# A change to a kernel

A Trainium2 kernel in raw Bass. Each change is traced through the code before it is run; then its result is given, and at the end why.

## The kernel

This version passes the check below. Parts that the changes do not touch are left out, as marked.

~~~python
from contextlib import ExitStack
import numpy as np
import concourse.bass as bass
from concourse import mybir
F32 = mybir.dt.float32
BF16 = mybir.dt.bfloat16
U32 = mybir.dt.uint32
I32 = mybir.dt.int32
ALU = mybir.AluOpType
ACT = mybir.ActivationFunctionType
AX = mybir.AxisListType.X
T = 2048
# ... lines 13 to 21 stand in the diff
GONE = -3.3e38
CAP = 10.0
SHRINK = 0.9
HU = 176 * 8
class Ev:
    every = []
    def __init__(self, nc, ctx, name, names, step=1):
        self.sem = ctx.enter_context(nc.semaphore(name))
# ... lines 30 to 33 left out
    def __call__(self, name):
        assert self.names[self.k % len(self.names)] == name, (name, self.names, self.k)
        self.k += 1
        return self.sem, self.step
    def at(self, name, c):
        return self.sem, self.step * (len(self.names) * c + self.place[name])
    def total(self):
        return self.sem, self.step * self.k
class Once:
    def __init__(self, engine):
        self.engine, self.seen = engine, {}
    def wait_ge(self, sem, val):
        if self.seen.get(id(sem), 0) < val:
            self.seen[id(sem)] = val
            self.engine.wait_ge(sem, val)
class Banks:
    def __init__(self, banks):
        self.banks, self.until, self.n, self.of = banks, [()] * len(banks), 0, {}
    def take(self, key, *until):
        k = self.n % len(self.banks)
        self.n += 1
        old, self.until[k] = self.until[k], until
        self.of[key] = self.banks[k]
        return self.banks[k], old
class Stage:
    pass
def fill(slots, n):
    k = 0
    for _ in slots:
        k += 1
        yield
    assert k <= n, (k, n)
    for _ in range(n - k):
# ... lines 67 to 74 stand in the diff
        _program(nc, t, ctx)
def _program(nc, t, ctx):
    made = [0]
    def sb(shape, dt=F32):
        made[0] += 1
        return ctx.enter_context(nc.sbuf_tensor(f"sb{made[0]}", shape, dt))
    def two(shape, dt=F32):
        return [sb(shape, dt), sb(shape, dt)]
    def one(shape, dt=F32):
        return [sb(shape, dt)] * 2
# ... lines 85 to 92 stand in the diff
    NC_ = t["cst"].shape[1]
    cst = sb([128, NC_])
    off = [0]
    def cpart(n):
        o = off[0]
        off[0] += n
# ... lines 99 to 104 stand in the diff
    w1p, w2p, wcm, b12, bcm = sb([128, 256]), sb([128, 128]), sb([128, 6]), sb([128, 2]), sb([128, 3])
    wsi, wso, wex, wga, gb = sb([128, 512]), sb([128, 128]), sb([128, 1024]), sb([128, 8]), sb([1, 8])
    lqkv, lwo = sb([128, 384]), sb([128, 128])
    rqk, rvx, rof = sb([128, 256]), sb([128, 1024]), sb([128, 1024])
# ... lines 109 to 123 left out
    wsem = {g: ctx.enter_context(nc.semaphore(f"w_{g}")) for g in [*groups, "cst", "bf"]}
    wval = {**{g: 16 * len(v) for g, v in groups.items()}, "cst": 16, "bf": 16 * 5}
    def loaded(g):
        return wsem[g], wval[g]
# ... lines 128 to 134 stand in the diff
    flg, fl = sb([128, 2 * NT]), sb([128, 2])
    FV, FP = ev("flag_V", ["sum", "is"]), ev("flag_P", ["sum"])
    def norm(s, src, xt_done, tile=lambda c: c % NT):
        s.st, s.xn, s.xt, s.src, s.xt_done = two([128, 16]), one([128, 128]), one([128, 128]), src, xt_done
        s.tile = tile
    f = Stage()
# ... lines 141 to 162 stand in the diff
    o_.G = ev("out_G", ["u0", "u1", "m0", "a0", "b0", "c0", "m1", "a1", "b1", "c1", "cl"])
    o_.P2, o_.A2 = ev("out_P2", ["T", "mm"]), ev("out_A2", ["oT", "x"])
    o_.dT, o_.pu, o_.pm, o_.oo = one([128, 128]), two([128, 512]), two([128, 512]), one([128, 256])
    Sh = sb([128, 1024])
    sl = Stage()
    sl.S, sl.V = ev("slow_S", ["q", "k", "v", "out", "back"], 16), ev("slow_V", ["o"])
    a_ = Stage()
    a_.name = "ffn0"
    a_.P = ev("ffn0_P", LN_P + ["gt", "in", "tn", "bc0", "bc1", "mm"])
    a_.A = ev("ffn0_A", LN_A + ["lg", "th", "ab", "ex", "sT", "x"])
    a_.V = ev("ffn0_V", LN_V + ["mx", "g1", "g2", "rc", "m", "ix", "cp", "a", "b", "s1", "s2", "hw0", "hw1"])
    a_.G = ev("ffn0_G", LN_G + ["ng", "p", "ad"])
# ... lines 175 to 185 left out
    p_ = Stage()
    p_.name = "pal"
    p_.P = ev("pal_P", LN_P + ["ip", "rT", "t0", "t1", "t2", "t3", "gm", "h0", "h1", "k0", "k1", "z"]
              + [f"acc{k}" for k in range(8)] + ["mm"])
    p_.A = ev("pal_A", LN_A + ["b", "q0", "q1", "it", "pt", "t0", "t1", "t2", "t3", "h0", "h1", "k0", "k1", "th",
                               "ex", "ab", "rl", "c", "x"])
    p_.V = ev("pal_V", LN_V + ["lg", "m1", "x1", "mr", "m2", "x2", "i1", "fi", "cl", "z", "mx", "rc"])
    p_.G = ev("pal_G", LN_G + ["g1", "ga", "gb", "gc", "gd", "r", "n1", "n2", "k0", "k1", "d1", "d2", "ng", "f1", "f2",
                               "u1", "wk", "u4"] + [f"pr{k}" for k in range(8)])
    p_.lP, p_.lA = ev("pal_lP", ["l"]), ev("pal_lA", ["l"])
    p_.V0, p_.G0 = ev("pal_V0", ["i", "z"]), ev("pal_G0", ["d"])
    def logit(e, c, j):
        return e.sem, j + 1 + 40 * (c // NT) + sum(i // 4 + 1 for i in range(c % NT))
    p_.cs, p_.tab, p_.dsc = ev("pal_cs", ["cs"], 16), ev("pal_tab", ["tab"], 16), ev("pal_dsc", ["dsc"], 16)
    p_.rel, p_.gat = ev("pal_rel", ["rel"] * 4, 16), ev("pal_gat", ["gat"] * 15, 16)
    norm(p_, lambda c: a_.A.at("x", f2(c)), lambda c: p_.P.at("ip", c))
    PhT, LG, GA = sb([128, T]), sb([128, T]), sb([128, 15, 128])
    PT = sb([128, 128 * 16 + 16])
    hats = sb([128, 2, 15, 16])
    p_.bb, p_.r, p_.h, p_.n, p_.it = sb([128, 512]), one([128, 256]), one([128, 256]), two([128, 16]), one([128, 128])
# ... lines 206 to 211 stand in the diff
    l_.A = ev("lin_A", LN_A + ["v1", "v2", "vv", "ex", "s0", "s1", "s2", "yT", "x"])
    l_.G = ev("lin_G", LN_G + ["one", "q", "u0", "u1", "u2", "m0", "m1", "m2", "r", "y"])
    l_.V = ev("lin_V", LN_V + ["r0", "r1", "r2", "rc"])
    norm(l_, lambda c: a_.A.at("x", f4(c)), lambda c: l_.P.at("in", c))
    l_.q, l_.S, l_.y, l_.ea = one([128, 400]), sb([128, 1152]), one([128, 432]), o_.pu[0]
# ... lines 217 to 219 left out
    b_.P = ev("ffn1_P", LN_P + ["gt", "tn", "u0", "b0", "u1", "b1", "u2", "b2", "sh", "mm"])
    b_.A = ev("ffn1_A", LN_A + ["xb", "th", "sT", "r0", "r1", "h0", "r2", "h1", "s1", "s2", "h2", "x"])
    b_.V = ev("ffn1_V", LN_V + ["m", "ix", "cp", "a", "b", "s1", "s2", "v0", "v1", "v2"])
    b_.G = ev("ffn1_G", LN_G + ["b", "p", "ad", "g1", "g2"])
# ... lines 224 to 234 left out
    d_.P = ev("dec_P", LN_P + ["qk", "cw", "v0", "v1", "mm"])
    d_.A = ev("dec_A", LN_A + ["qk", "t", "l", "x"])
    d_.V = ev("dec_V", LN_V + ["p0", "p1"] + [f"s{k}" for k in range(8)])
    d_.G = ev("dec_G", LN_G + ["l1", "l2", "c0", "q0", "c1", "q1"])
# ... lines 239 to 241 left out
    end = ev("out", ["x"], 16)
    def chain(stages):
        def of(c):
# ... lines 245 to 261 stand in the diff
                if n < NT:
                    scan(n, k, 0)
                    ahead += [g for at, g in later if at == k]
                ahead = [g for g in ahead if next(g, 0) is None]
                live = [g for g in live if next(g, 0) is None]
                if n < NT:
                    scan(n, k, 1)
                elif not live:
                    break
            n += 1
# ... lines 272 to 280 left out
    def _(e):
        w = Once(e)
        def bank(key, *until):
            b, old = bk.take(key, *until)
            for sem, val in old:
                w.wait_ge(sem, val)
            return b
        def norm(s, c):
# ... lines 289 to 292 left out
            w.wait_ge(*loaded("cst"))
            w.wait_ge(*s.A.at("xn", c))
            e.transpose(b[:, 0:128], s.xn[c % 2][:, :], ident).then_inc(*s.P("T"))
            yield
        def front(c):
            yield from norm(f, c)
            b = bank(("front", "qkv", c), f.A.at("pv", c))
            w.wait_ge(*loaded("front"))
            w.wait_ge(*f.A.at("xt", c))
            e.matmul(b[:, 0:384], f.xt[c % 2][:, :], wq[:, :], start=True, stop=False)
            e.matmul(b[:, 0:384], ones[0:1, :], bq[:, :], start=False, stop=True).then_inc(*f.P("qkv"))
            yield
            if c >= NT:
                return
# ... lines 307 to 313 stand in the diff
            e.transpose(b[:, 128:256], f.pv[c % 2][:, :], ident).then_inc(*f.P2("kv"))
            yield
        def gram(c):
            for j in range(4):
                yield
                b = bank(("gram", j, c), (g_.A.sem, 4 * c + j + 1))
                w.wait_ge(*loaded("cst"))
                w.wait_ge(g_.G.sem, 4 * c + j + 1)
# ... lines 322 to 356 stand in the diff
                    b = bank(("out", h, c), o_.A.at(f"Sh{h}", c))
                    w.wait_ge(*o_.G.at(f"u{h}", c))
                    w.wait_ge(*o_.A.at(f"Sh{h}", c - 1))
# ... lines 360 to 366 left out
            else:
                w.wait_ge(*sl.S.at("back", c - NT))
            b = bank(("out", "T", c), o_.A2.at("oT", c))
            e.transpose(b[:, 0:128], o_.oo[c % 2][:, 0:128], ident).then_inc(*o_.P2("T"))
            yield
            b = bank(("out", "mm", c), o_.A2.at("x", c))
            w.wait_ge(*loaded("out"))
            w.wait_ge(*x_in(c))
            w.wait_ge(*o_.A2.at("oT", c))
            e.matmul(b[:, 0:128], o_.oo[c % 2][:, 128:256], woT[:, :], start=True, stop=False)
            e.matmul(b[:, 0:128], ones[0:1, :], bo[:, :], start=False, stop=False)
            e.matmul(b[:, 0:128], ident, X[:, i, :], start=False, stop=True).then_inc(*o_.P2("mm"))
            yield
        def turn(s, c):
            b = bank((s.name, "tn", c), s.A.at("sT", c))
            w.wait_ge(*loaded("bf"))
# ... lines 383 to 385 left out
        def ffn0(s, number):
            def of(tile_c):
# ... lines 388 to 390 left out
                w.wait_ge(*loaded("ffn0"))
# ... lines 392 to 394 left out
                e.matmul(b[:, 0:8], ones[0:1, :], gb[:, :], start=False, stop=True).then_inc(*s.P("gt"))
# ... lines 396 to 420 left out
                e.matmul(b[:, 0:128], ident, X[:, s.tile(c), :], start=False, stop=True).then_inc(*s.P("mm"))
                yield
            return of
        def pal_(c):
# ... lines 425 to 482 left out
            for p in range(2):
                w.wait_ge(*p_.A.at(f"k{p}", c))
                hv = p_.H2[p][:, :].rearrange("p (c k) -> p c k", k=16)
                for q in range(2):
                    rows = slice(64 * p + 32 * q, 64 * p + 32 * q + 32)
# ... lines 488 to 586 left out
                e.matmul(b[:, 0:128], ident, X[:, s.tile(c), :], start=False, stop=True).then_inc(*s.P("mm"))
                yield
            return of
        def dec_(c):
# ... lines 591 to 619 left out
            x.then_inc(*d_.P("mm"))
# ... lines 621 to 624 left out
        w.wait_ge(*loaded("pal"))
        e.matmul(b[:, 0:128], pal[:, 0:128], wo2[:, :], start=True, stop=True)
        e.matmul(b[:, 128:256], pal[:, 128:256], wo2[:, :], start=True, stop=True).then_inc(*PP("pw"))
# ... lines 628 to 630 left out
        e.matmul(b[0:1, 0:1], fl[:, 0:1], ones[:, 0:1], start=True, stop=True).then_inc(*FP("sum"))
# ... lines 632 to 635 left out
    def _(e):
# ... lines 637 to 648 left out
        def front(c):
            yield from norm(f, c)
            yield
            ss = f.ss[c % 2]
            w.wait_ge(*f.G.at("z", c - 2))
            w.wait_ge(*f.A.at("sq", c))
            e.tensor_reduce(ss[:, 0:32], f.sq[:, :].rearrange("p (h d) -> p h d", d=8), AX, ALU.add).then_inc(*f.V("ss"))
            yield
            yield
# ... lines 658 to 697 stand in the diff
                ins.then_inc(loop, 1)
                e.wait_ge(loop, 1)
# ... lines 700 to 723 left out
            e.tensor_copy(sm[:, 19:20], sm[:, 18:19]).then_inc(*sl.V("o"))
# ... lines 725 to 728 left out
        def pick(s, c, key, val):
# ... lines 730 to 736 left out
            w.wait_ge(*loaded("cst"))
# ... lines 738 to 880 left out
        def dec_(c):
# ... lines 882 to 886 left out
            for h in range(2):
                if c < NT - 1:
                    w.wait_ge(*p_.P.at("k1", c + 1))
                w.wait_ge(*d_.A.at("qk", c))
                w.wait_ge(*d_.P.at(f"v{h}", c))
                e.tensor_tensor(d_.pv[h][:, :].rearrange("p (f t) -> p f t", f=4),
                                bk.of["dec", "v", h, c][:, :].rearrange("p (f t) -> p f t", f=4),
                                qk[:, 128:256].unsqueeze(1).to_broadcast([128, 4, 128]), ALU.mult).then_inc(*d_.V(f"p{h}"))
# ... lines 895 to 899 left out
            for k in range(8):
# ... lines 901 to 903 left out
                                     ALU.mult, ALU.add).then_inc(*d_.V(f"s{k}"))
                if k % 2:
# ... lines 906 to 913 stand in the diff
        w.wait_ge(*loaded("pal"))
        fast(front, gram, tile, scan)
# ... lines 916 to 920 left out
        e.tensor_scalar(flag[:, :], bk.of["flag"][0:1, 0:1], 0.0, None, ALU.is_gt).then_inc(*FV("is"))
# ... lines 922 to 925 left out
    def _(e):
        w = Once(e)
        def norm(s, c):
# ... lines 929 to 932 left out
            w.wait_ge(*s.P.at("T", c - 1))
            w.wait_ge(*s.G.at("ln", c))
            e.activation(xn[:, :], X[:, s.tile(c), :], ACT.Identity, bias=st[:, 11:12],
                         scale=st[:, 9:10]).then_inc(*s.A("xn"))
            yield
            w.wait_ge(*s.xt_done(c - 1))
            w.wait_ge(*s.P.at("T", c))
            e.activation(xt[:, :], bk.of[s.name, "T", c][:, 0:128], ACT.Copy).then_inc(*s.A("xt"))
            yield
        def add(s_P, s_A, key, c, i):
            w.wait_ge(*s_P.at("mm", c))
            e.activation(X[:, i, :], bk.of[key][:, 0:128], ACT.Copy).then_inc(*s_A("x"))
        def front(c):
            kq, ss = KQ[c % 4], f.ss[c % 2]
            yield from norm(f, c)
            b = bk.of["front", "qkv", c]
            w.wait_ge(*f.V.at("ss", c - 1))
# ... lines 950 to 956 stand in the diff
            e.activation(kq[:, :], b[:, 0:256], ACT.Copy).then_inc(*f.A("kq"))
            w.wait_ge(*f.P2.at("kv", min(c - 2, NT - 1)))
            e.activation(f.pv[c % 2][:, :], b[:, 256:384], ACT.Copy).then_inc(*f.A("pv"))
            yield
            yield
            w.wait_ge(*f.G.at("mx", c))
            e.activation(ss[:, 0:32], ss[:, 32:64], ACT.Sqrt).then_inc(*f.A("rt"))
            yield
            yield
# ... lines 966 to 1001 stand in the diff
                    at = slice(512 * h, 512 * h + 512)
                    w.wait_ge(*o_.G.at(f"m{h}", c - 1))
                    w.wait_ge(*o_.P.at(f"s{h}", c))
                    e.activation(Sh[:, at], bk.of["out", h, c][:, :], ACT.Copy).then_inc(*o_.A(f"Sh{h}"))
                    w.wait_ge(*o_.G.at(f"c{h}", c - 1))
                    w.wait_ge(*o_.A.at(f"Sh{h}", c))
                    e.activation(o_.pm[h][:, :], Sh[:, at], ACT.Square).then_inc(*o_.A(f"sq{h}"))
                    w.wait_ge(*PG.at("n100", 0))
# ... lines 1010 to 1014 left out
            w.wait_ge(*o_.P2.at("mm", c - 1))
            w.wait_ge(*o_.P2.at("T", c))
            e.activation(oo[:, 128:256], bk.of["out", "T", c][:, 0:128], ACT.Copy,
                         scale=-1.0 if c < NT else 1.0).then_inc(*o_.A2("oT"))
# ... lines 1019 to 1021 left out
        def ffn0(s, number):
            def of(tile_c):
# ... lines 1024 to 1029 left out
                e.activation(t[:, 68:76], bk.of[s.name, "gt", c][:, 0:8], ACT.Copy).then_inc(*s.A("lg"))
                w.wait_ge(*s.V.at("g2", c - 1))
                w.wait_ge(*s.P.at("in", c))
                e.activation(s.th[:, :].rearrange("p (u t) -> p u t", u=2), b3[:, :, 0, :], ACT.Tanh,
                             scale=0.5).then_inc(*s.A("th"))
                e.activation(s.ab[:, :], bk.of[s.name, "in", c][:, :], ACT.Copy).then_inc(*s.A("ab"))
# ... lines 1036 to 1047 left out
                add(s.P, s.A, (s.name, "mm", c), c, s.tile(c))
                yield
            return of
        def turn(s, c):
# ... lines 1052 to 1169 left out
        def ffn1(s, number):
            def of(tile_c):
# ... lines 1172 to 1185 left out
                for k, m in enumerate((512, 512, 384)):
# ... lines 1187 to 1189 left out
                    e.activation(s.r[k][:, 0:m], bk.of[s.name, "u", k, c][:, 0:m], ACT.Relu).then_inc(*s.A(f"r{k}"))
# ... lines 1191 to 1193 left out
                w.wait_ge(*s.P.at("mm", c - 1))
# ... lines 1195 to 1197 left out
                e.activation(sh[:, 0:128], bk.of[s.name, "sh", c][:, 0:128], ACT.Relu).then_inc(*s.A("s1"))
                e.activation(sh[0:48, 128:256], bk.of[s.name, "sh", c][0:48, 128:256], ACT.Relu).then_inc(*s.A("s2"))
# ... lines 1200 to 1202 left out
                add(s.P, s.A, (s.name, "mm", c), c, s.tile(c))
                yield
            return of
        def square(s, c, k):
            m = (512, 512, 384)[k]
            w.wait_ge(*s.P.at("mm", c - 1))
            w.wait_ge(*s.V.at(f"v{k}", c))
            e.activation(s.h[c % 2][:, 512 * k:512 * k + m], s.r[k][:, 0:m], ACT.Square).then_inc(*s.A(f"h{k}"))
        def dec_(c):
            yield from norm(d_, c)
            b = bk.of["dec", "qk", c]
            w.wait_ge(*d_.G.at("q1", c - 1))
            w.wait_ge(*d_.P.at("qk", c))
            e.activation(d_.qk[c % 2][:, :], b[:, 0:256], ACT.Copy).then_inc(*d_.A("qk"))
# ... lines 1217 to 1219 left out
            w.wait_ge(*PG.at("hb", 0))
            w.wait_ge(*d_.V.at("s7", c - 1))
            w.wait_ge(*d_.P.at("cw", c))
            e.activation(d_.l[c % 2][:, 0:128], bk.of["dec", "cw", c][:, 0:128], ACT.Tanh, bias=hb2[:, :],
                         scale=0.5).then_inc(*d_.A("l"))
# ... lines 1225 to 1230 left out
                      (ffn1(b_, f6), N_FFN1), (dec_, N_DEC), (ffn1(b_, f8), N_FFN1)])
        w.wait_ge(*PP.at("pw", 0))
        e.activation(palWo[:, :], bk.of["prep"][:, 0:256], ACT.Copy).then_inc(*PA("pw"))
# ... lines 1234 to 1240 stand in the diff
    @block.gpsimd
    def _(e):
        w = Once(e)
        def norm(s, c):
# ... lines 1245 to 1248 left out
            w.wait_ge(*loaded("cst"))
# ... lines 1250 to 1258 left out
        def front(c):
            kq, ss = KQ[c % 4], f.ss[c % 2]
            yield from norm(f, c)
            yield
            w.wait_ge(*f.V.at("ss", c))
            e.tensor_scalar(ss[:, 32:64], ss[:, 0:32], 1e-24, None, ALU.max).then_inc(*f.G("mx"))
            yield
            yield
            w.wait_ge(*f.V.at("rc", c))
            e.tensor_tensor(ss[:, 0:32], ss[:, 64:96], ss[:, 64:96], ALU.mult).then_inc(*f.G("q2"))
            w.wait_ge(*f.G.at("q2", c))
            e.tensor_tensor(ss[:, 0:32], ss[:, 0:32], ss[:, 32:64], ALU.mult).then_inc(*f.G("h2"))
            w.wait_ge(*f.G.at("h2", c))
            e.tensor_scalar(ss[:, 0:32], ss[:, 0:32], -0.5, 1.5, ALU.mult, ALU.add).then_inc(*f.G("h"))
            w.wait_ge(*f.G.at("h", c))
            e.tensor_tensor(ss[:, 64:96], ss[:, 64:96], ss[:, 0:32], ALU.mult).then_inc(*f.G("rs"))
            kv = kq[:, :].rearrange("p (h d) -> p h d", d=8)
            w.wait_ge(*f.A.at("kq", c))
            w.wait_ge(*f.G.at("rs", c))
# ... lines 1278 to 1298 stand in the diff
            if c >= NT:
                return
            kq, dT, oo = KQ[c % 4], o_.dT[c % 2], o_.oo[c % 2]
            yield
            w.wait_ge(*f.A2.at("kn", c))
            w.wait_ge(*o_.A.at("dT", c))
# ... lines 1305 to 1314 left out
            for h in range(2):
# ... lines 1316 to 1327 left out
                w.wait_ge(*o_.P2.at("T", c - 1))
# ... lines 1329 to 1383 left out
            e.tensor_scalar(h[:, 0:128], r[:, 0:128], nr[:, 4:5], 1.0, ALU.mult, ALU.mult).then_inc(*p_.G("k0"))
            e.tensor_scalar(h[:, 128:256], r[:, 128:256], nr[:, 5:6], 1.0, ALU.mult, ALU.mult).then_inc(*p_.G("k1"))
# ... lines 1386 to 1509 left out
        def dec_(c):
# ... lines 1511 to 1514 left out
            w.wait_ge(*PG.at("b2", 0))
# ... lines 1516 to 1536 left out
        e.dma_start(identb[:, :], t["cst"][:, 0:128]).then_inc(wsem["bf"], 16)
# ... lines 1538 to 1540 left out
        w.wait_ge(*loaded("dec"))
        e.tensor_scalar(hb2[:, :], cb2[:, :], 0.5, None, ALU.mult).then_inc(*PG("hb"))
        w.wait_ge(*PA.at("bt", 0))
        e.tensor_scalar(bse[:, 1:2], bse[:, 0:1], 0.05, 0.05, ALU.mult, ALU.add).then_inc(*PG("b1"))
        e.tensor_scalar(bse[:, 2:3], bse[:, 0:1], 0.55, 0.55, ALU.mult, ALU.add).then_inc(*PG("b2"))
        e.memset(n100[:, :], -CAP * CAP).then_inc(*PG("n100"))
        e.memset(PT[:, 2048:2064], 0.0).then_inc(*PG("zp"))
        e.memset(zrow[:, :], 0.0).then_inc(*PG("zr"))
# ... lines 1549 to 1553 left out
    def _(e):
        w = Once(e)
        def x_load(k, c):
            e.dma_start(X[:, 4 * k:4 * k + 4, :],
                        t["x"].rearrange("(i p) d -> p i d", p=128)[:, 4 * k:4 * k + 4, :]).then_inc(xld[k], 16)
# ... lines 1559 to 1565 stand in the diff
                w.wait_ge(*f.A.at("pv", c))
                w.wait_ge(*f.G.at("z", c))
# ... lines 1568 to 1581 stand in the diff
        def out(c):
            if c >= NT:
                i = c - NT
                src = t["qkv"][128 * i:128 * i + 128, :].rearrange("t (a h d) -> a h t d", a=3, h=16)
# ... lines 1586 to 1596 stand in the diff
            yield
        def pal_(c):
            i = c % NT
# ... lines 1600 to 1607 left out
            w.wait_ge(*p_.G.at("k1", c))
# ... lines 1609 to 1621 left out
            for q in range(4):
                e.dma_start(p_.rl[32 * q + 16:32 * q + 17, :].rearrange("a (c k) -> a c k", k=16),
                            dscr[128 * i + 32 * q:128 * i + 32 * q + 32, :].unsqueeze(0)).then_inc(*p_.rel("rel"))
# ... lines 1625 to 1636 left out
        e.dma_start(cst[:, :], t["cst"]).then_inc(wsem["cst"], 16)
        for g, parts in groups.items():
            for to, name in parts:
                e.dma_start(to[:, :], t[name]).then_inc(wsem[g], 16)
# ... lines 1641 to 1643 left out
        w.wait_ge(*PG.at("zr", 0))
# ... lines 1645 to 1652 left out
def constants():
    p = np.arange(128)
    eye = np.eye(128)
    cols = [eye, p[:, None] <= p[None, :], p[:, None] // 8 == p[None, :] // 8, (p[:, None] == 127) & (p[None, :] >= 0),
            np.where(p[None, :] <= p[:, None], 0.0, NEG)]
# ... lines 1658 to 1664 stand in the diff
    c, s = np.cos(ang), np.sin(ang)
    cs = np.concatenate([c, c, -s, s], axis=1).astype(np.float32)
    cs = np.ascontiguousarray(cs.reshape(NT, 128, 256).transpose(1, 0, 2).reshape(128, NT * 256))
    sel = (np.arange(HU)[None, :] // 176 == np.arange(24)[:, None] % 8).astype(np.float32)
    return np.ascontiguousarray(cst), cs, sel
def kernel(**inputs):
    import concourse.bacc as _bacc
    from concourse.bass_utils import run_bass_kernel_spmd as _run
    I = {k: np.asarray(v) for k, v in inputs.items()}
    nc = _bacc.Bacc("TRN2", target_bir_lowering=False, num_devices=1)
    cst, cs, sel = constants()
# ... lines 1676 to 1692 left out
    arrays = {
# ... lines 1694 to 1700 left out
        "b12": np.stack([np.tile(b("b1"), 2), np.tile(b("b2"), 2)], axis=1),
        "bcm": np.tile(np.concatenate([b("bc"), b("bm")])[None, :], (128, 1)),
# ... lines 1703 to 1707 left out
        "sel": sel, "one8": np.tile(np.eye(8, dtype=np.float32), (3, 1)),
# ... lines 1709 to 1726 left out
~~~

## The check

Each version is built for the chip and then run in the instruction-level simulator with its race detector on. The run must end, and the outputs must be finite and agree with the reference within bounds. A version can fail by a data race, a semaphore race, a deadlock, NaN or inf, wrong values, a read of memory that it has not written, or a refusal by the build. The simulator fills memory that was never written with NaN and refuses most reads of bytes that still belong to an earlier tile.

## Change 1, to the kernel above

~~~diff
--- before.py
+++ after.py
@@ -13,9 +13,13 @@
 D = 128
 NT = T // 128
 B = 8
-LW = 2 * B - 1
-STEPS = 2
-SLOTS = 128 // STEPS
+NPAIR = 64
+SLOTS = NPAIR
+HIST = 14
+LW = HIST + 1
+ROW = HIST + 4
+COMB = 8
+BIG = 3.0e38
 BETA = 0.9
 CUTS = ((0, 6), (6, 11), (11, 16))
 NEG = -3.0e38
@@ -67,8 +71,8 @@
         yield
 LN_V, LN_G, LN_A, LN_P = ["bs", "ba"], ["le", "lr", "lm", "ln"], ["xn", "xt"], ["T"]
 N_LN = 4
-N_FRONT = N_LN + 6
-N_GRAM = 9
+N_FRONT = N_LN + 7
+N_GRAM = 11
 N_OUT, N_FFN0, N_PAL, N_LIN, N_FFN1, N_DEC = 7, N_LN + 11, N_LN + 60, N_LN + 11, N_LN + 12, N_LN + 11
 def program(nc, t):
     with ExitStack() as ctx:
@@ -85,8 +89,8 @@
     def ev(name, names, step=1):
         return Ev(nc, ctx, name, names, step)
     banks = [ctx.enter_context(nc.psum_tensor(f"ps{i}", [128, 512], F32)) for i in range(8)]
-    psc, pss, pb = banks[0], banks[1], banks[2]
-    bk = Banks(banks[3:])
+    psS, psP, psD, pb = banks[0:4]
+    bk = Banks(banks[4:])
     flag = ctx.enter_context(nc.sbuf_tensor("flag", [1, 1], I32))
     loop = ctx.enter_context(nc.semaphore("loop"))
     X = sb([128, NT, 128])
@@ -99,6 +103,7 @@
         return cst[0:128, o:o + n]
     ident, triu, blk, last, neg = [cpart(128) for _ in range(5)]
     keep, iota8, mhalf, tpos, iota16, ones = cpart(16), cpart(8), cpart(2), cpart(16), cpart(16), cpart(128)
+    blk4, sign = cpart(32), cpart(1)
     wq, bq = sb([128, 384]), sb([1, 384])
     woT, bo = sb([128, 128]), sb([1, 128])
     wip, pal, wo2 = sb([128, 256]), sb([128, 256]), sb([128, 128])
@@ -128,7 +133,7 @@
     xld = [ctx.enter_context(nc.semaphore(f"x{k}")) for k in range(4)]
     def x_in(c):
         return xld[c % NT // 4], 16 * (c // NT + 1)
-    PP, PA, PV, PG = ev("prep_P", ["pw"]), ev("prep_A", ["pw", "bt"]), ev("prep_V", ["zW", "zK", "nk"]), \
+    PP, PA, PV, PG = ev("prep_P", ["pw"]), ev("prep_A", ["pw", "bt"]), ev("prep_V", ["zK", "zZ", "zD", "zP", "bP", "q1", "q2", "q3", "q4", "nk"]), \
         ev("prep_G", ["hb", "b1", "b2", "n100", "zp", "zr"])
     PD = ev("prep_D", ["zrow"], 16)
     palWo, hb2, bse, n100, negk, zrow = sb([128, 256]), sb([128, 1]), sb([128, 4]), sb([128, 1]), sb([128, 15]), sb([1, 128])
@@ -141,22 +146,34 @@
     f.name = "front"
     f.V, f.G = ev("front_V", LN_V + ["ss", "rc"]), ev("front_G", LN_G + ["mx", "q2", "h2", "h", "rs", "z"])
     f.A, f.P = ev("front_A", LN_A + ["sq", "kq", "pv", "rt"]), ev("front_P", LN_P + ["qkv"])
-    f.A2, f.P2, f.S2 = ev("front_A2", ["kT", "vT", "kn"]), ev("front_P2", ["kv"]), ev("front_S2", ["kb"] * 16, 16)
+    f.A2, f.P2 = ev("front_A2", ["kT", "kp", "k0", "k2", "v0", "v2", "z0", "z2", "kn"]), ev("front_P2", ["kv"])
+    f.V2 = ev("front_V2", ["kz"])
     f.D = ev("front_D", ["qk", "v"], 16)
     norm(f, x_in, lambda c: f.P.at("qkv", c))
     KQ = [sb([128, 256]) for _ in range(4)]
-    KB = [sb([128, 4, 128]) for _ in range(3)]
     f.sq, f.ss, f.pv = sb([128, 256]), two([128, 96]), two([128, 128])
-    KT, W, DL = sb([128, T + 16]), sb([128, T + 16]), sb([128, 512])
+    KT = two([128, HIST + 128])
+    KM, VM, KZT = [[sb(x) for _ in range(3)] for x in ([128, NPAIR, 3], [128, NPAIR, 3], [128, 512])]
+    KZ = sb([128, 16, 32])
     g_ = Stage()
     g_.G, g_.P, g_.A = ev("gram_G", ["k"] * 4), ev("gram_P", ["s"] * 4), ev("gram_A", ["ac"] * 4)
+    g_.B, g_.M = ev("gram_B", ["b"] * 4), ev("gram_M", ["k1", "v1"])
     g_.pp = two([128, 32 * LW])
-    AC = two([128, 128, LW])
+    AC = two([128, NPAIR, 3, LW])
     NB = T // B
     sc = Stage()
-    sc.clip, sc.col, sc.mask, sc.add = [ctx.enter_context(nc.semaphore(f"scan_{x}")) for x in ("clip", "col", "mask", "add")]
-    sc.o, sc.dT, sc.p, sc.mm = [ctx.enter_context(nc.semaphore(f"scan_{x}")) for x in ("o", "dT", "p", "mm")]
-    SBR, dTb = two([128, 128]), two([128, 128])
+    sc.mul, sc.run, sc.turn, sc.p, sc.mask, sc.mm, sc.add, sc.ds, sc.first, sc.q, sc.back = [
+        ctx.enter_context(nc.semaphore(f"scan_{x}"))
+        for x in ("mul", "run", "turn", "p", "mask", "mm", "add", "ds", "first", "q", "back")]
+    SB, R, DS = two([128, 32]), two([128, 32]), two([128, 128])
+    Q = sb([128, 32, 3 * ROW])
+    def at(buf, o, *dims):
+        ap = buf[:, :]
+        return bass.AP(ap.tensor, ap.offset + o, [list(ap.ap[0]), *[list(d) for d in dims]])
+    def prow(t, j):
+        return 3 * ROW * (4 * (t % 2) + j)
+    def dat(i, par):
+        return 16 + i + COMB * (ROW - 1 + 2 * ROW * par)
     o_ = Stage()
     o_.name = "out"
     o_.P, o_.A = ev("out_P", ["dT", "s0", "s1"]), ev("out_A", ["dT", "Sh0", "sq0", "fl0", "Sh1", "sq1", "fl1"])
@@ -206,6 +223,8 @@
     p_.u, p_.s, p_.csb, p_.z, p_.c = two([128, 16], U32), two([128, 160]), one([128, 256]), sb([128, 48]), sb([128, 256])
     p_.rl, p_.H1, p_.H2, p_.pr = sb([128, 512]), two([128, 512]), two([128, 512]), two([128, 512])
     table, dscr = t["table"], t["dscr"]
+    sl.q, sl.k = LG[0:16, 0:1024], LG[0:16, 1024:2048]
+    sl.v, sl.o = [x[0:16, :, :, :].rearrange("p a b c -> p (a b c)")[:, 0:1024] for x in AC]
     l_ = Stage()
     l_.name = "lin"
     l_.P = ev("lin_P", LN_P + ["in", "s0", "s1", "s2", "yT", "mm"])
@@ -245,17 +264,19 @@
             for s, n in stages:
                 yield from fill(s(c), n)
         return of
-    def fast(front, gram, tile, scan):
-        for c in (0, 1):
-            for _ in front(c):
-                pass
+    def fast(front, gram, tile, scan, first=lambda: None):
+        for _ in front(0):
+            pass
         for _ in gram(0):
             pass
+        for _ in front(1):
+            pass
+        first()
         ahead, live, n = [], [], 0
         while n < NT or live:
             if n < NT:
                 later = [(0, fill(front(n + 2), N_FRONT))] if n + 2 < NT else []
-                later += [(N_FRONT + 2, fill(gram(n + 1), N_GRAM))] if n + 1 < NT else []
+                later += [(N_FRONT + 1, fill(gram(n + 1), N_GRAM))] if n + 1 < NT else []
             if 0 < n <= NT:
                 live.append(tile(n - 1))
             for k in range(SLOTS):
@@ -307,7 +328,7 @@
             yield
             yield
             yield
-            b = bank(("front", "kv", c), f.A2.at("vT", c))
+            b = bank(("front", "kv", c), f.A2.at("z2", c))
             w.wait_ge(*f.A.at("pv", c))
             w.wait_ge(*f.G.at("z", c))
             e.transpose(b[:, 0:128], KQ[c % 4][:, 128:256], ident)
@@ -322,35 +343,36 @@
                 e.matmul(b[:, 0:32 * LW], blk, g_.pp[j % 2][:, :], start=True, stop=True).then_inc(*g_.P("s"))
                 yield
         def scan(n, k, late):
-            gb_, q = divmod(k, 4)
-            g = 16 * n + gb_
-            if g == 0 or g + 1 == NB:
+            if not late:
                 return
-            j, o = divmod(g - 1, 16)
-            rows = slice(32 * (o % 4), 32 * (o % 4) + B)
-            if q == 0 and late:
-                w.wait_ge(sc.add, g - 1)
-                w.wait_ge(sc.clip, B * g)
-                at = 128 * (j % 4) + B * o
-                e.matmul(psc[rows, 0:128], DL[:, at:at + B], ident, start=True, stop=True).then_inc(sc.o, 1)
-            if q == 1 and late:
-                w.wait_ge(*f.S2.at("kb", j))
-                w.wait_ge(sc.mask, g - 1)
-                w.wait_ge(sc.dT, g)
-                e.matmul(pss[:, 0:128], KB[j % 3][rows, o // 4, :], dTb[g % 2][rows, :], start=g == 1, stop=True,
-                         skip_group_check=True).then_inc(sc.p, 1)
-            if q == 3 and not late:
-                w.wait_ge(*f.A2.at("kT", B * (g + 1) // 128))
-                w.wait_ge(sc.add, g - 1)
-                w.wait_ge(sc.mask, g)
-                e.matmul(psc[:, 256:256 + B], SBR[g % 2][:, :], KT[:, B * (g + 1):B * (g + 2)], start=True,
-                         stop=True).then_inc(sc.mm, 1)
+            g, j = 16 * n + k // 4 - 1, k % 4
+            if g < 0 or g + 2 >= NB:
+                return
+            c, o = divmod(g, 16)
+            if j == 0:
+                w.wait_ge(*f.V2.at("kz", c))
+                w.wait_ge(sc.turn, g + 1)
+                for q in range(4):
+                    rows = slice(32 * q, 32 * q + 32)
+                    x = e.matmul(psS[rows, 0:32], KZT[c % 3][rows, 32 * o:32 * o + 32], R[g % 2][rows, :], start=g == 0,
+                                 stop=True, skip_group_check=True)
+                x.then_inc(sc.p, 1)
+            if j == 2:
+                c2, o2 = divmod(g + 2, 16)
+                w.wait_ge(*g_.M.at("k1", c2))
+                w.wait_ge(sc.mask, g + 1)
+                for q in range(4):
+                    rows = slice(32 * q, 32 * q + 32)
+                    x = e.matmul(psS[rows, 64:76], SB[g % 2][rows, :],
+                                 KM[c2 % 3][rows, 4 * o2:4 * o2 + 4, :].rearrange("p a b -> p (a b)"), start=True, stop=True,
+                                 skip_group_check=True)
+                x.then_inc(sc.mm, 1)
         def out(c):
             i = c % NT
             if c < NT:
                 b = bank(("out", "dT", c), o_.A.at("dT", c))
-                w.wait_ge(sc.clip, 128 * (c + 1))
-                e.transpose(b[:, 0:128], DL[:, 128 * (c % 4):128 * (c % 4) + 128], ident).then_inc(*o_.P("dT"))
+                w.wait_ge(sc.ds, 8 * (c + 1))
+                e.transpose(b[:, 0:128], DS[c % 2][:, :], ident).then_inc(*o_.P("dT"))
                 yield
                 yield
                 for h in range(2):
@@ -658,40 +680,76 @@
             w.wait_ge(*f.A.at("rt", c))
             e.reciprocal(ss[:, 64:96], ss[:, 0:32]).then_inc(*f.V("rc"))
             yield
+            if c >= NT:
+                return
+            yield
+            yield
+            w.wait_ge(sc.p, 16 * (c - 2))
+            w.wait_ge(*f.A2.at("z2", c))
+            e.transpose(KZT[c % 3][:, :], KZ[:, :, :].rearrange("p a b -> p (a b)")).then_inc(*f.V2("kz"))
+            yield
         def gram(c):
             yield
         def scan(n, k, late):
             if not late:
                 return
-            for s in (128 * n + 2 * k, 128 * n + 2 * k + 1):
-                g, r = divmod(s, B)
-                base = 0 < g < NB - 1
-                d = DL[:, s % 512:s % 512 + 1]
-                w.wait_ge(*f.A2.at("vT", min(n + 1, NT - 1)))
-                w.wait_ge(*o_.P.at("dT", n - 4))
-                w.wait_ge(sc.col, s)
-                e.tensor_scalar(d, W[:, s:s + 1], -1.0, 1.0, ALU.max, ALU.min).then_inc(sc.clip, 1)
-                if base and r == 5:
-                    w.wait_ge(sc.mm, g - 2)
-                    w.wait_ge(sc.p, g)
-                    e.tensor_tensor(SBR[g % 2][:, :], pss[:, 0:128], blk, ALU.mult).then_inc(sc.mask, 1)
-                if base and r == 7:
-                    at = B * (g + 1)
-                    w.wait_ge(sc.mm, g)
-                    w.wait_ge(sc.col, s)
-                    e.tensor_tensor(W[:, at:at + B], W[:, at:at + B], psc[:, 256:256 + B], ALU.add).then_inc(sc.add, 1)
-                m = min(LW - r, T - 1 - s)
-                if m > 0:
-                    if r == 7:
-                        w.wait_ge(sc.add, min(g, NB - 2))
-                    w.wait_ge(*g_.A.at("ac", n))
-                    w.wait_ge(sc.clip, s + 1)
-                    e.scalar_tensor_tensor(out=W[:, s + 1:s + 1 + m], in0=AC[n % 2][:, s - 128 * n, 0:m], scalar=d,
-                                           in1=W[:, s + 1:s + 1 + m], op0=ALU.mult, op1=ALU.add).then_inc(sc.col, 1)
+            i, j, blk_ = NPAIR * n + k, k % 4, 16 * n + k // 4
+            state = 0 < blk_ < NB - 1
+            if k == 0 and n == 0:
+                w.wait_ge(*PV.at("zP", 0))
+                w.wait_ge(*g_.M.at("v1", 0))
+                for t_ in range(2):
+                    e.tensor_copy(at(psP, prow(t_, 0) + ROW - 3, [3 * ROW, 4], [ROW, 3]),
+                                  VM[0][:, 4 * t_:4 * t_ + 4, :]).then_inc(sc.first, 1)
+            if j == 0 and state:
+                g = blk_ - 1
+                w.wait_ge(*PV.at("zD", 0))
+                w.wait_ge(sc.run, i)
+                w.wait_ge(sc.p, g - 1)
+                last_ = (k - 1) % NPAIR
+                e.transpose(R[g % 2][:, :], at(psD, dat(last_ - 15, 0), [2 * ROW * COMB, 2], [1, 16])).then_inc(sc.turn, 1)
+            if k == 0 and n:
+                w.wait_ge(sc.run, i)
+                e.tensor_copy(at(psD, dat(-8, 0), [2 * ROW * COMB, 2], [1, 8]),
+                              at(psD, dat(NPAIR - 8, 0), [2 * ROW * COMB, 2], [1, 8])).then_inc(sc.back, 1)
+            m = 4 + j
+            p = prow(blk_, j)
+            w.wait_ge(g_.B.sem, 4 * n + k // 16 + 1)
+            w.wait_ge(*PV.at("zD", 0))
+            w.wait_ge(sc.back, n)
+            w.wait_ge(sc.run, i)
+            e.tensor_tensor(at(psP, p + ROW - 3 - 2 * m, [ROW, 3], [2, m], [1, 2]),
+                            AC[n % 2][:, k, :, HIST - 2 * m:HIST].rearrange("p r (a b) -> p r a b", b=2),
+                            at(psD, dat(k - m, 0), [0, 3], [1, m], [2 * ROW * COMB, 2]), ALU.mult).then_inc(sc.mul, 1)
+            skip = ROW - 3 - 2 * m
+            w.wait_ge(sc.q, 4 * n + k // 16 + 1)
+            w.wait_ge(sc.first, 2)
+            w.wait_ge(sc.add, blk_ - 1)
+            w.wait_ge(sc.mul, i + 1)
+            e.tensor_tensor_scan(at(psD, 16 + k + COMB * skip, [COMB, 3 * ROW - skip]),
+                                 at(psP, p + skip, [1, 3 * ROW - skip]),
+                                 Q[:, i % 32, skip:3 * ROW], 0.0, ALU.subtract, ALU.min).then_inc(sc.run, 1)
+            if j == 1 and state:
+                g = blk_ - 1
+                w.wait_ge(sc.mm, g - 1)
+                w.wait_ge(sc.p, g + 1)
+                e.tensor_tensor(SB[g % 2][:, :], psS[:, 0:32], blk4, ALU.mult).then_inc(sc.mask, 1)
+            if j == 3 and state:
+                g = blk_ - 1
+                c2, o2 = divmod(g + 2, 16)
+                w.wait_ge(*g_.M.at("v1", c2))
+                w.wait_ge(sc.mm, g + 1)
+                e.tensor_tensor(at(psP, prow(g, 0) + ROW - 3, [3 * ROW, 4], [ROW, 3]), VM[c2 % 3][:, 4 * o2:4 * o2 + 4, :],
+                                psS[:, 64:76].rearrange("p (a b) -> p a b", b=3), ALU.add).then_inc(sc.add, 1)
+            if k % 8 == 7:
+                w.wait_ge(*o_.P.at("dT", n - 2))
+                w.wait_ge(sc.run, i + 1)
+                e.tensor_copy(DS[n % 2][:, 2 * k - 14:2 * k + 2].rearrange("p (a b) -> p b a", b=2),
+                              at(psD, dat(k - 7, 0), [2 * ROW * COMB, 2], [1, 8])).then_inc(sc.ds, 1)
         def slow(c):
             i = c - NT
-            q, k, v, o = W[0:16, 0:1024], W[0:16, 1024:2048], Sh[0:16, :], KT[0:16, 0:1024]
-            S, tmp, sm = KT[0:16, 1024:1088], KT[0:16, 1088:1152], KT[0:16, 1152:1184]
+            q, k, v, o = sl.q, sl.k, sl.v, sl.o
+            S, tmp, sm = Sh[0:16, 0:64], Sh[0:16, 64:128], Sh[0:16, 128:160]
             w.wait_ge(*sl.S.at("out", i - 1))
             w.wait_ge(*sl.S.at("v", i))
             def then(ins):
@@ -906,8 +964,18 @@
                     yield
         tile = chain([(out, N_OUT), (ffn0(a_, f2), N_FFN0), (pal_, N_PAL), (ffn0(a_, f4), N_FFN0), (lin, N_LIN),
                       (ffn1(b_, f6), N_FFN1), (dec_, N_DEC), (ffn1(b_, f8), N_FFN1)])
-        e.memset(W[:, T:T + 16], 0.0).then_inc(*PV("zW"))
-        e.memset(KT[:, T:T + 16], 0.0).then_inc(*PV("zK"))
+        e.memset(KT[0][:, 0:HIST], 0.0).then_inc(*PV("zK"))
+        e.memset(KZ[:, :, :], 0.0).then_inc(*PV("zZ"))
+        e.memset(psD[:, :], 0.0).then_inc(*PV("zD"))
+        e.memset(psP[:, :], 0.0).then_inc(*PV("zP"))
+        w.wait_ge(*PV.at("zP", 0))
+        e.memset(at(psP, ROW, [3 * ROW, 8]), BIG).then_inc(*PV("bP"))
+        e.memset(Q[:, :, :], BIG).then_inc(*PV("q1"))
+        w.wait_ge(*PV.at("q1", 0))
+        e.memset(Q[:, :, ROW:ROW + 1], 0.0).then_inc(*PV("q2"))
+        e.memset(Q[:, :, ROW - 2:ROW], 1.0).then_inc(*PV("q3"))
+        e.memset(Q[:, :, 3 * ROW - 2:3 * ROW], 1.0).then_inc(*PV("q4"))
+        w.wait_ge(*PV.at("q4", 0))
         w.wait_ge(*loaded("cst"))
         e.tensor_scalar(negk[:, :], keep[:, 0:15], -1.0, 3.0e38, ALU.add, ALU.mult).then_inc(*PV("nk"))
         w.wait_ge(*PV.at("nk", 0))
@@ -950,7 +1018,6 @@
             w.wait_ge(*f.P.at("qkv", c))
             e.activation(f.sq[:, :], b[:, 0:256], ACT.Square).then_inc(*f.A("sq"))
             if c < NT:
-                w.wait_ge(*f.S2.at("kb", c - 4))
                 w.wait_ge(*o_.G.at("m1", c - 4))
             else:
                 w.wait_ge(*f.D.at("v", c - NT - 2))
@@ -966,36 +1033,63 @@
             if c >= NT:
                 return
             b = bk.of["front", "kv", c]
-            at = slice(128 * c, 128 * c + 128)
+            k4 = b[:, 0:128].rearrange("p (a b) -> p a b", b=2)
+            v4 = b[:, 128:256].rearrange("p (a b) -> p a b", b=2)
+            km, vm = KM[c % 3], VM[c % 3]
+            w.wait_ge(g_.G.sem, 4 * (c - 1))
+            w.wait_ge(*PV.at("zK", 0))
             w.wait_ge(*f.P2.at("kv", c))
-            e.activation(KT[:, at], b[:, 0:128], ACT.Copy).then_inc(*f.A2("kT"))
-            e.activation(W[:, at], b[:, 128:256], ACT.Copy).then_inc(*f.A2("vT"))
+            e.activation(KT[c % 2][:, HIST:HIST + 128], b[:, 0:128], ACT.Copy).then_inc(*f.A2("kT"))
+            e.activation(KT[(c + 1) % 2][:, 0:HIST], b[:, 128 - HIST:128], ACT.Copy).then_inc(*f.A2("kp"))
+            w.wait_ge(*g_.M.at("v1", c - 3))
+            w.wait_ge(sc.mm, 16 * (c - 2) - 2)
+            e.activation(km[:, :, 0], k4[:, :, 0], ACT.Copy).then_inc(*f.A2("k0"))
+            e.activation(km[:, :, 2], k4[:, :, 1], ACT.Copy, scale=-1.0).then_inc(*f.A2("k2"))
+            yield
+            w.wait_ge(sc.add, 16 * (c - 2) - 2)
+            e.activation(vm[:, :, 0], v4[:, :, 0], ACT.Copy).then_inc(*f.A2("v0"))
+            e.activation(vm[:, :, 2], v4[:, :, 1], ACT.Copy, scale=-1.0).then_inc(*f.A2("v2"))
+            w.wait_ge(*PV.at("zZ", 0))
+            w.wait_ge(*f.V2.at("kz", c - 1))
+            for par in range(2):
+                e.activation(KZ[:, :, 16 * par + 12:16 * par + 16],
+                             b[:, 0:128].rearrange("p (a b c) -> p a b c", b=4, c=2)[:, :, :, par], ACT.Copy,
+                             scale=BETA if par else -BETA).then_inc(*f.A2(f"z{2 * par}"))
             e.activation(kq[:, 128:256], kq[:, 128:256], ACT.Copy, scale=-BETA).then_inc(*f.A2("kn"))
             yield
         def gram(c):
             for j in range(4):
                 yield
-                w.wait_ge(sc.col, 128 * (c - 1))
+                w.wait_ge(sc.run, NPAIR * (c - 1))
+                w.wait_ge(sc.q, 4 * (c - 1))
+                w.wait_ge(*g_.M.at("v1", c - 2))
                 w.wait_ge(g_.P.sem, 4 * c + j + 1)
-                e.activation(AC[c % 2][:, 32 * j:32 * j + 32, :].rearrange("p a b -> p (a b)"),
-                             bk.of["gram", j, c][:, 0:32 * LW], ACT.Copy, scale=-BETA).then_inc(*g_.A("ac"))
-                yield
+                e.activation(AC[c % 2][:, 16 * j:16 * j + 16, 0:3:2, :],
+                             bk.of["gram", j, c][:, 0:32 * LW].rearrange("p (a b c) -> p a b c", b=2, c=LW), ACT.Copy,
+                             scale=-BETA).then_inc(*g_.A("ac"))
+                yield
+        def bounds(n, m):
+            w.wait_ge(*PV.at("q4", 0))
+            w.wait_ge(sc.run, NPAIR * n + 16 * m - 16)
+            w.wait_ge(g_.A.sem, 4 * n + m + 1)
+            e.activation(Q[:, 16 * (m % 2):16 * (m % 2) + 16, 2 * ROW - 2:2 * ROW],
+                         AC[n % 2][:, 16 * m:16 * m + 16, 2, HIST:LW].to_broadcast([128, 16, 2]), ACT.Abs).then_inc(sc.q, 1)
         def scan(n, k, late):
-            g = 16 * n + k // 4
-            if g == 0 or g + 1 == NB or k % 4 or not late:
+            if not late or k % 16 != 4:
                 return
-            o = (g - 1) % 16
-            rows = slice(32 * (o % 4), 32 * (o % 4) + B)
-            w.wait_ge(sc.p, g - 2)
-            w.wait_ge(sc.o, g)
-            e.activation(dTb[g % 2][rows, :], psc[rows, 0:128], ACT.Copy).then_inc(sc.dT, 1)
+            m = k // 16
+            if m < 3:
+                bounds(n, m + 1)
+            elif n + 1 < NT:
+                bounds(n + 1, 0)
         def out(c):
             i = c % NT
             oo = o_.oo[c % 2]
             if c < NT:
                 w.wait_ge(*o_.G.at("u1", c - 1))
                 w.wait_ge(*o_.P.at("dT", c))
-                e.activation(o_.dT[c % 2][:, :], bk.of["out", "dT", c][:, 0:128], ACT.Copy).then_inc(*o_.A("dT"))
+                w.wait_ge(*loaded("cst"))
+                e.activation(o_.dT[c % 2][:, :], bk.of["out", "dT", c][:, 0:128], ACT.Copy, scale=sign).then_inc(*o_.A("dT"))
                 yield
                 yield
                 for h in range(2):
@@ -1234,7 +1328,7 @@
         w.wait_ge(*loaded("dec"))
         e.activation(bse[:, 0:1], dec[:, :], ACT.Tanh, scale=0.5).then_inc(*PA("bt"))
         w.wait_ge(*loaded("pal"))
-        fast(front, gram, tile, scan)
+        fast(front, gram, tile, scan, lambda: bounds(0, 0))
         w.wait_ge(*FV.at("is", 0))
         with e.If(e.value_load(flag[0:1, 0:1]) > 0):
             again(front, tile)
@@ -1278,21 +1372,29 @@
             e.tensor_tensor(kv, kv, ss[:, 64:96].unsqueeze(2).to_broadcast([128, 32, 8]), ALU.mult).then_inc(*f.G("z"))
             yield
         def gram(c):
-            kt0 = KT[:, :]
-            if c < NT - 1:
-                w.wait_ge(*f.A2.at("kT", c + 1))
-            else:
-                w.wait_ge(*PV.at("zK", 0))
+            km, vm, ac = KM[c % 3], VM[c % 3], AC[c % 2]
+            def middle(j):
+                rows = slice(16 * j, 16 * j + 16)
+                w.wait_ge(g_.A.sem, 4 * c + j + 1)
+                e.tensor_tensor(ac[:, rows, 1, 0:HIST], ac[:, rows, 0, 0:HIST],
+                                ac[:, rows, 2, HIST:LW].to_broadcast([128, 16, HIST]), ALU.mult).then_inc(*g_.B("b"))
+            w.wait_ge(*f.A2.at("kp", c - 1))
+            w.wait_ge(*f.A2.at("k2", c))
             for j in range(4):
-                t0 = 128 * c + 32 * j
-                k1 = KT[:, t0:t0 + 32].unsqueeze(2).to_broadcast([128, 32, LW])
-                k2 = bass.AP(kt0.tensor, kt0.offset + t0 + 1, [list(kt0.ap[0]), [1, 32], [1, LW]])
-                w.wait_ge(*f.A2.at("kT", c))
                 w.wait_ge(g_.P.sem, 4 * c + j - 1)
-                e.tensor_tensor(g_.pp[j % 2][:, :].rearrange("p (a b) -> p a b", b=LW), k2, k1,
+                e.tensor_tensor(g_.pp[j % 2][:, :].rearrange("p (a b c) -> p a b c", b=2, c=LW),
+                                at(KT[c % 2], 32 * j, [2, 16], [0, 2], [1, LW]),
+                                km[:, 16 * j:16 * j + 16, 0:3:2].unsqueeze(3).to_broadcast([128, 16, 2, LW]),
                                 ALU.mult).then_inc(*g_.G("k"))
                 yield
-                yield
+                if j:
+                    middle(j - 1)
+                yield
+            middle(3)
+            w.wait_ge(*f.A2.at("v2", c))
+            for to, name in ((km, "k1"), (vm, "v1")):
+                e.tensor_tensor(to[:, :, 1], to[:, :, 0], ac[:, :, 2, HIST], ALU.mult).then_inc(*g_.M(name))
+            yield
         def scan(n, k, late):
             pass
         def out(c):
@@ -1559,7 +1661,7 @@
         def nothing(c):
             yield
         def front(c):
-            kq, kb = KQ[c % 4], KB[c % 3]
+            kq = KQ[c % 4]
             if c >= NT:
                 i = c - NT
                 w.wait_ge(*f.D.at("v", i - 1))
@@ -1568,14 +1670,6 @@
                 e.dma_start(t["qkv"][128 * i:128 * i + 128, 0:256], kq[:, :]).then_inc(*f.D("qk"))
                 e.dma_start(t["qkv"][128 * i:128 * i + 128, 256:384], f.pv[c % 2][:, :]).then_inc(*f.D("v"))
                 return
-            for _ in range(9):
-                yield
-            w.wait_ge(*f.S2.at("kb", c - 1))
-            w.wait_ge(sc.p, 16 * (c - 2))
-            w.wait_ge(*f.A2.at("kn", c))
-            for b in range(16):
-                e.dma_start(kb[32 * (b % 4):32 * (b % 4) + B, b // 4, :],
-                            kq[B * b:B * b + B, 128:256]).then_inc(*f.S2("kb"))
             yield
         def scan(n, k, late):
             pass
@@ -1586,11 +1680,12 @@
                 w.wait_ge(*f.D.at("v", i))
                 w.wait_ge(*sl.V.at("o", i - 1))
                 w.wait_ge(*sl.S.at("back", i - 1))
-                for a, (name, to) in enumerate((("q", W[0:16, 0:1024]), ("k", W[0:16, 1024:2048]), ("v", Sh[0:16, :]))):
+                w.wait_ge(*p_.V.at("x2", c - 1))
+                for a, (name, to) in enumerate((("q", sl.q), ("k", sl.k), ("v", sl.v))):
                     e.dma_start(to.rearrange("h (t d) -> h t d", d=8), src[a]).then_inc(*sl.S(name))
                 w.wait_ge(*sl.V.at("o", i))
                 e.dma_start(t["osl"][128 * i:128 * i + 128, :].rearrange("t (h d) -> h t d", h=16),
-                            KT[0:16, 0:1024].rearrange("h (t d) -> h t d", d=8)).then_inc(*sl.S("out"))
+                            sl.o.rearrange("h (t d) -> h t d", d=8)).then_inc(*sl.S("out"))
                 w.wait_ge(*sl.S.at("out", i))
                 w.wait_ge(*o_.P2.at("T", c - 1))
                 e.dma_start(o_.oo[c % 2][:, 0:128], t["osl"][128 * i:128 * i + 128, :]).then_inc(*sl.S("back"))
@@ -1658,7 +1753,8 @@
     k = np.arange(16)
     keep = k[None, :] <= p[:, None]
     cols += [keep, np.tile(np.arange(8), (128, 1)), np.full((128, 2), -0.5),
-             128 * k[None, :] + p[:, None] + 1, np.tile(k, (128, 1)), np.ones((128, 128))]
+             128 * k[None, :] + p[:, None] + 1, np.tile(k, (128, 1)), np.ones((128, 128)),
+             p[:, None] // 8 % 4 == np.arange(32)[None, :] // 8, np.where(p[:, None] % 2 == 0, 1.0, -1.0)]
     cst = np.concatenate([np.asarray(c, np.float32) for c in cols], axis=1)
     inv = (1.0 / np.power(np.float32(10000.0), np.arange(64, dtype=np.float32) / np.float32(64))).astype(np.float32)
     ang = np.arange(T, dtype=np.float32)[:, None] * inv[None, :]
~~~

### Trace

1. Hunks, in order.
- Constants: `SLOTS` 64, `HIST` 14, `LW` 15, `ROW` 18, `COMB` 8; `N_FRONT` 11, `N_GRAM` 11.
- PSUM: `psS, psP, psD, pb` take banks 0–3; `bk` rotates over 4 banks, not 5.
- `cst` gains `blk4`, `sign`; `prep_V` gets ten names.
- `KB`, `W`, `DL`, `f.S2` go; `KT` becomes two [128,142] buffers; `KM`, `VM`, `KZT`, `KZ`, `f.V2` are new.
- `g_.B`, `g_.M` added; `AC` is [128,64,3,15]; new scan semaphores, `SB`, `R`, `DS`, `Q`.
- Slow-path buffers move to `LG`, `AC`, `Sh`.
- `fast`: front(0), gram(0), front(1), `first()`; gram(n+1) starts at slot 12.
- TensorE: the kv bank frees on `z2`; the scan issues two groups of four matmuls into `psS`; `out` transposes `DS`.
- VectorE: `KZT` transpose, scan rewritten, prep memsets.
- ScalarE: front writes `KT`, `km`, `vm`, `KZ`; gram writes `AC` rows 0 and 2; `bounds` writes `Q`; `dT` scaled by `sign`.
- GpSimd: gram reads `KT[c % 2]`, fills row 1 of `AC`, `km`, `vm`.
- Sync: the `kb` DMAs go; the slow path gains a wait on `x2`.

2. Yield counts. Does `fill` assert? The VectorE front has 1+2+1+2+1 = 7 yields after `norm`, and `N_FRONT = N_LN + 7` allows 7. GpSimd gram has 9 against 11. The yields inside `norm` are partly left out.

3. Space. Removed per partition: 6144+16512+2048+15360+2048 = 42112 bytes. Added: 1136+4608+6144+2048+23040+512+1024+6912+132 = 45556. Growth is about 3.4 KiB; the total cannot be formed.

4. Bounds and operands. `psP` spans 8×54 = 432 columns. The scan output ends at 16+63+8×53 = 503, under 512. `dat(i,0)` = 152+i and `dat(i,1)` = 440+i; `dat(-8,0)` = 144. The multiply, scan, mask and add each take one PSUM tensor input and write fp32. No new GpSimd operand lies in PSUM. On a VectorE transpose with a PSUM source the Trainium skill does not say.

5. First reads. `psD`, `psP`, `Q`, `KZ` are memset; VectorE waits `q4` before `fast`, and ScalarE waits `zZ` and `zK`. `AC[..., 1, HIST]` is never written, and the multiply reads only `HIST - 2 * m:HIST`. Row 1 columns 0–13 arrive under `g_.B`, awaited at `4 * n + k // 16 + 1`. `km[:, :, 1]` is read after `g_.M.at("k1", c2)`. No unwritten read appears.

6. The body of `KT`. `kT` of front(c) writes `KT[c % 2][:, 14:142]`, last read by gram(c−2). The wait `w.wait_ge(g_.G.sem, 4 * (c - 1))` counts all four products of grams 0 to c−2. That covers this write.

7. The head of `KT`. The next line writes `KT[(c + 1) % 2][:, 0:HIST]` (`kp`). That buffer is `KT[(c - 1) % 2]`, which gram(c−1) reads through `at(KT[c % 2], 32 * j, [2, 16], [0, 2], [1, LW])`. At j=0 this covers columns 0 to 44, the head included. Is `kp` of front(c) held until gram(c−1) has read? That needs `g_.G` ≥ 4c−3, and the wait asks for 4c−4.
- c=1: the wait is 0, but ScalarE runs gram(0) first and there waits `g_.P` 1 to 4, each behind `g_.G.sem, 4 * c + j + 1`. Ordered.
- c=2: front(2) occupies slots 0–10 of n=0, gram(1) starts at slot 12. ScalarE writes `KT[1][:, 0:14]` after `g_.G` ≥ 4 and `kv` of tile 2; its own gram(1) comes later in its stream.
- GpSimd gram(1) at j=0 waits `kp` of tile 0, `k2` of tile 1 and `g_.P` ≥ 3. All three were reached before the loop. Its last front step is `z` of tile 2, which precedes `kv` and so precedes the ScalarE write. No tile is live at n=0 to add a wait.
- So the GpSimd read and the ScalarE write both follow `z` of tile 2 and neither waits for the other.
- c=9 waits 32 while gram(8) gives 33 to 36; c=15 waits 56 while gram(14) gives 57 to 60.
This is an unordered write and read of the same SBUF bytes on two engines, first at n=0. Where the write wins, gram(1) takes the tail of tile 2 in place of the tail of tile 0.

8. Accumulation in `psS`. At j=0 the state matmul writes `psS[rows, 0:32]` with `start=g == 0`, so it relies on accumulating. At j=2 a matmul writes `psS[rows, 64:76]` with `start=True`. The Trainium skill, PSUM — Partial Sum Buffer, states that such a matmul clears the written-bits of the whole bank on the quadrants it writes, and that a later matmul without the flag overwrites where bits are clear. g=0 sets the bits, the j=2 group clears them, and g=1 overwrites. The state then holds one block only. Before the change these groups sat in separate banks, `pss` and `psc`. The result is finite and wrong, unless the flag path recomputes it; the lines that form the flag are left out.

9. Other traffic in `psS`. The state matmul g follows mask g−1, since TensorE waited `sc.mask` for its j=2 group. The j=2 write follows add g−1: the scan of block g+1 waits `sc.add, blk_ - 1` before mask g issues. Add g−1 against state matmul g is linked through `sc.turn`, issued next on VectorE, and the wait on that later VectorE increment covers the add. The four matmuls of a group use different row tiles and different quadrants; the same page measured the error only within one quadrant and quotes a stricter vendor rule, so this stays open.

10. `psD` reuse. Scan k overwrites `dat(k - 8, 0)` with element 16. The `R` transpose and the `DS` copy read that column just before, with only `sc.mul` between them and the scan. These are same-engine write-after-read pairs, and VectorE's wait on `sc.mul`, raised by the multiply issued after both reads, orders them.

11. Deadlock. VectorE front(c) waits `sc.p` ≥ 16n at slot 10; that count comes from g=16n−1 at slot 0. ScalarE waits `sc.mm` and `sc.add` ≥ 16n−2, reached in tile n−1. `bounds(n, m + 1)` at k=16m+4 waits `sc.run` ≥ 64n+16m, already issued. `bounds(n + 1, 0)` at k=52 needs gram(n+1), issued by slot 22. The last add is g=253, count 254, which block 255 awaits. `sc.ds` reaches 8 per tile. The release points of the four rotating banks are mostly left out.

12. Removed waits. `kb` guarded `KQ` reuse against the deleted DMAs, and `m1` of c−4 remains. `KZT[c % 3]` reuse waits `sc.p` 16(c−2), the end of tile c−3. `KZ` reuse waits `kz` of c−1.

13. Forecast. Step 7 shows two accesses to `KT[1][:, 0:14]` with no order on any schedule, met in the first scan tile. The lost accumulation of step 8 shows only at the final comparison. The matmuls left open in step 9 would also be races, if the stricter rule applies. A build refusal is possible but not shown by the printed lines. The run is expected to stop on a data race.

Verdict before the run: it fails with a data race (chance of passing: 3 in 100).

### Result

The version failed with a data race.

~~~text
RaceCondition: Single-core race (core 0)
WRITE(sb61) without proper synchronization with prior op READ(sb61) which is Pool instruction #57, but this WRITE is only synchronized with Pool instructions through #56.
Prior Instruction I-39504 :  PL TensorTensor wait:S[gram_P]>=3 out=[dt.float32@sb72_set:[[480, 128], [1, 480]]] in=[dt.float32@sb61_set:[[142, 128], [2, 16], [0, 2], [1, 15]], dt.float32@sb63_set:[[192, 128], [3, 16], [2, 2], [0, 15]]] op=AluOpType.mult  update:S[gram_G]++1
Current Instruction I-32574 : ACT Activation out=[dt.float32@sb61_set:[[142, 128], [1, 14]]] in=[dt.float32@ps5_set+114:[[512, 128], [1, 14]], 0, 1, 0] func=ActivationFunctionType.Copy  update:S[front_A2]++1
~~~

## Trying a fix

Step 7 found it: `sb61` is `KT[1]`, Pool #57 is gram(1)'s first product, and the Activation write is `kp` of front(2), synchronized only through #56. GpSimd, the reader, should carry the head over. Step 8's lost accumulation is hidden behind it and mended too.

~~~diff
--- before.py
+++ after.py
@@ -147,5 +147,5 @@
     f.V, f.G = ev("front_V", LN_V + ["ss", "rc"]), ev("front_G", LN_G + ["mx", "q2", "h2", "h", "rs", "z"])
     f.A, f.P = ev("front_A", LN_A + ["sq", "kq", "pv", "rt"]), ev("front_P", LN_P + ["qkv"])
-    f.A2, f.P2 = ev("front_A2", ["kT", "kp", "k0", "k2", "v0", "v2", "z0", "z2", "kn"]), ev("front_P2", ["kv"])
+    f.A2, f.P2 = ev("front_A2", ["kT", "k0", "k2", "v0", "v2", "z0", "z2", "kn"]), ev("front_P2", ["kv"])
     f.V2 = ev("front_V2", ["kz"])
     f.D = ev("front_D", ["qk", "v"], 16)
@@ -158,5 +158,5 @@
     g_ = Stage()
     g_.G, g_.P, g_.A = ev("gram_G", ["k"] * 4), ev("gram_P", ["s"] * 4), ev("gram_A", ["ac"] * 4)
-    g_.B, g_.M = ev("gram_B", ["b"] * 4), ev("gram_M", ["k1", "v1"])
+    g_.B, g_.M = ev("gram_B", ["b"] * 4), ev("gram_M", ["kp", "k1", "v1"])
     g_.pp = two([128, 32 * LW])
     AC = two([128, NPAIR, 3, LW])
@@ -353,8 +353,12 @@
                 w.wait_ge(*f.V2.at("kz", c))
                 w.wait_ge(sc.turn, g + 1)
+                w.wait_ge(sc.mask, g)
                 for q in range(4):
                     rows = slice(32 * q, 32 * q + 32)
-                    x = e.matmul(psS[rows, 0:32], KZT[c % 3][rows, 32 * o:32 * o + 32], R[g % 2][rows, :], start=g == 0,
-                                 stop=True, skip_group_check=True)
+                    x = e.matmul(psS[rows, 0:32], KZT[c % 3][rows, 32 * o:32 * o + 32], R[g % 2][rows, :], start=True,
+                                 stop=g == 0, skip_group_check=True)
+                    if g:
+                        x = e.matmul(psS[rows, 0:32], ident[rows, rows], SB[(g - 1) % 2][rows, :], start=False, stop=True,
+                                     skip_group_check=True)
                 x.then_inc(sc.p, 1)
             if j == 2:
@@ -1038,8 +1042,8 @@
             km, vm = KM[c % 3], VM[c % 3]
             w.wait_ge(g_.G.sem, 4 * (c - 1))
+            w.wait_ge(*g_.M.at("kp", c - 2))
             w.wait_ge(*PV.at("zK", 0))
             w.wait_ge(*f.P2.at("kv", c))
             e.activation(KT[c % 2][:, HIST:HIST + 128], b[:, 0:128], ACT.Copy).then_inc(*f.A2("kT"))
-            e.activation(KT[(c + 1) % 2][:, 0:HIST], b[:, 128 - HIST:128], ACT.Copy).then_inc(*f.A2("kp"))
             w.wait_ge(*g_.M.at("v1", c - 3))
             w.wait_ge(sc.mm, 16 * (c - 2) - 2)
@@ -1379,6 +1383,8 @@
                 e.tensor_tensor(ac[:, rows, 1, 0:HIST], ac[:, rows, 0, 0:HIST],
                                 ac[:, rows, 2, HIST:LW].to_broadcast([128, 16, HIST]), ALU.mult).then_inc(*g_.B("b"))
-            w.wait_ge(*f.A2.at("kp", c - 1))
+            w.wait_ge(*g_.M.at("kp", c - 1))
             w.wait_ge(*f.A2.at("k2", c))
+            w.wait_ge(g_.G.sem, 4 * c - 3)
+            e.tensor_copy(KT[(c + 1) % 2][:, 0:HIST], KT[c % 2][:, 128:HIST + 128]).then_inc(*g_.M("kp"))
             for j in range(4):
                 w.wait_ge(g_.P.sem, 4 * c + j - 1)
~~~

GpSimd copies the head only after `4 * c - 3` products, and `kT` of c waits for the copy of c−2, so both reuses of `KT` are ordered without new buffers or semaphores. Each state group now starts afresh and adds the masked state from `SB`, so the correction's `start=True` destroys nothing. The risk is a further race or wrong value in the rewritten scan; a pass is about even. Chance of passing: 52 in 100.

The patched version passed the check.

The run confirms the patch as a whole. The `KT` part cures the race: each buffer reuse is ordered after its last reader. "Step 8's lost accumulation is hidden behind it" is not shown: no run tests that hunk alone, and none is on a chip. That hunk gives up accumulating the state in `psS` across blocks, for a second matmul per quadrant, and `w.wait_ge(sc.mask, g)` repeats a wait TensorE had already made.

## Why change 1 failed

The rule is the one that the message applies: a write must be ordered after the last reader of the bytes it replaces. The old wait covered grams up to c−2, enough for the body; the head's last reader is gram(c−1), one product further. Before the change `KT` held the whole sequence, with no rotation between tiles. A chip could be harmed too: the Trainium skill, Trainium Architecture — The Big Picture, states that engines are ordered only by semaphores, so gram(1) could read tile 2's tail in place of tile 0's.

The trace in hindsight. Step 7 decided it.

Step 5, "`AC[..., 1, HIST]` is never written", is false as worded: the slow path's DMA into `sl.v` fills the first 1024 elements of `AC[0]` on partitions 0–15.

Step 13 said that the lost accumulation "shows only at the final comparison"; the failing run ended before that comparison, and the patched version no longer accumulates the state in `psS` across blocks but carries it through `SB`. Whether the unpatched `psS` lines would have given wrong outputs is not shown; the flag lines are left out.

The lines doubted in step 9 still stand in the patched version, unreported by the simulator, so step 13's "would also be races" is not borne out by the run. The build accepted the PSUM-source transpose and the space. Steps 2, 8 and 11 rested partly on left-out lines.

To carry over. When one wait guards several writes into a rotating set of buffers, name the last reader for each write separately and compare the count it produces with the wait, since one wait may cover the body write and miss the head write by a tile.
